# A change to a kernel

A Trainium2 kernel in raw Bass. Each change is traced through the code before it is run; then its result is given, and at the end why.

## The inputs

From the reference program:

~~~python
kernel_name = 'mk_rec_standalone_d1_rec_r8_4e0ca1'
~~~

The reference program's inputs, by name, type and shape:

~~~text
r_x: int32 [32, 2048]
L0_rec_emb_v: float32 [12500, 64]
L0_rec_at_w: float32 [64, 64]
L0_rec_at_b: float32 [64]
L0_rec_at_h: float32 [64, 1]
L0_rec_p: float32 [64, 1]
L0_rec_w0: float32 []
L0_rec_w1: float32 [12500, 1]
~~~

## The kernel

This version passes the check below. Lines that stand in the diff are not repeated here, as marked.

~~~python
from contextlib import ExitStack
import concourse.bass as bass
from concourse import mybir
FIELDS, BATCH, EMB, HID, VOCAB = 32, 2048, 64, 64, 12500
QUARTERS = 4
NB = BATCH // QUARTERS
NM = NB // QUARTERS
FILL_M = 4
FILLS = NM // FILL_M
GROUP = FILL_M * QUARTERS
TILES = 2 * FILL_M
GATHERS = 2 * TILES
# ... lines 13 to 39 stand in the diff
            return ctx.enter_context(nc.sbuf_tensor(name, shape, dt))
        def ps(name, shape):
            return ctx.enter_context(nc.psum_tensor(name, shape, fp32))
        def sem(name):
            return ctx.enter_context(nc.semaphore(name))
        w_sb = sb("w_sb", [128, HID])
# ... lines 46 to 51 stand in the diff
        zeros = sb("zeros", [128, COLS], bf16)
        upper = sb("upper", [128, FIELDS])
        jrow_i = sb("jrow_i", [128, FIELDS], int32)
        prow_i = sb("prow_i", [128, 1], int32)
        bits_i = sb("bits_i", [128, 4], int32)
        row_i = sb("row_i", [128, 1])
        row_q = sb("row_q", [128, 1])
        pick_Q = sb("pick_Q", [128, QUARTERS])
        pick = sb("pick", [128, QUARTERS, 2 * QUARTERS - 1])
        idx_raw = sb("idx_raw", [128, NB], int32)
        idx = sb("idx", [128, NB], uint32)
# ... lines 63 to 105 stand in the diff
        w1_kept = sem("w1_kept")
        v_ready = sem("v_ready")
        pv_ready = sem("pv_ready")
        x_ready = sem("x_ready")
        z_ready = sem("z_ready")
        hid_ready = sem("hid_ready")
        scored = sem("scored")
        gram_ready = sem("gram_ready")
        gram_masked = sem("gram_masked")
        prod_ready = sem("prod_ready")
        part_ready = sem("part_ready")
        sigmoid_loaded = sem("sigmoid_loaded")
        logit_ready = sem("logit_ready")
        y_ready = sem("y_ready")
        y_stored = sem("y_stored")
        block = ctx.enter_context(nc.Block())
        def over_fills(eng, fill):
            fill(0, 0, True, False)
            with eng.Fori(1, FILLS - 2, 2) as t:
                fill(t, 1, False, False)
                fill(t + 1, 0, False, False)
            fill(FILLS - 1, (FILLS - 1) % 2, False, True)
        def gathered(t, parity):
            return 16 * GATHERS // 2 * (t - parity)
        @block.sync
        def _(sp):
            for q in range(QUARTERS):
# ... lines 133 to 152 stand in the diff
        @block.gpsimd
        def _(pool):
            nc.gpsimd.iota(prow_i[:, :], pattern=[[0, 1]], base=0, channel_multiplier=1)
            nc.gpsimd.iota(jrow_i[:, :], pattern=[[1, FIELDS]], base=0, channel_multiplier=0).then_inc(iotas_ready, 1)
            nc.gpsimd.memset(ident[:, :], 0.0).then_inc(ident_cleared, 1)
            pool.wait_ge(ident_cleared, 1)
            nc.gpsimd.affine_select(out=ident[:, :], in_=ident[:, :], compare_op=ALU.not_equal, fill=1.0, base=0,
                                    pattern=[[-1, 128]], channel_multiplier=1).then_inc(ident_ready, 1)
            def gather(t, parity, source):
                stage = idx_stage[parity]
                nc.gpsimd.tensor_copy(stage[:, :, :],
                                      idx[:, :].rearrange("p (a m) -> p a m", a=QUARTERS)[:, :, bass.ds(t * FILL_M, FILL_M)]
                                      ).then_inc(idx_staged, 1)
                pool.wait_ge(idx_staged, t + 1)
                pool.nop(nofuse=True)
                for g in range(2):
                    for m in range(FILL_M):
# ... lines 170 to 180 stand in the diff
                        at = bass.IndirectOffsetOnAxis(ap=idx[:, Q * NM + n:Q * NM + n + 1], axis=0)
# ... lines 182 to 199 stand in the diff
                refill(t + 1, 1)
            gather_w1(0)
            gather_w1(1)
        @block.vector
        def _(dve):
            dve.wait_ge(idx_loaded, 16 * QUARTERS)
            for k, (m0, m1) in enumerate(((0, FILL_M), (FILL_M, NM))):
                raws, wrap, total, ok = [z[:, :].rearrange("p (a m) -> p a m", a=QUARTERS)[:, :, m0:m1]
                                         for z in (idx_raw, idx_wrap, idx_sum, idx)]
                nc.vector.tensor_scalar(wrap, raws, 0.0, float(VOCAB), ALU.is_lt, ALU.mult).then_inc(idx_chain, 1)
                dve.wait_ge(idx_chain, 2 * k + 1)
                nc.vector.tensor_tensor(total, raws, wrap, ALU.add).then_inc(idx_chain, 1)
                dve.wait_ge(idx_chain, 2 * k + 2)
                nc.vector.tensor_scalar(ok, total, 0.0, float(VOCAB - 1), ALU.max, ALU.min).then_inc(idx_ready, 1)
            nc.vector.memset(zeros[:, :], 0.0)
            nc.vector.memset(score_w[:, :, :], 0.0).then_inc(score_w_cleared, 1)
            nc.vector.memset(pick[:, :, :], 0.0).then_inc(mask_chain, 1)
            dve.wait_ge(iotas_ready, 1)
            dve.wait_ge(mask_chain, 1)
            for Q in range(QUARTERS):
                nc.vector.memset(pick[32 * Q:32 * Q + 32, Q, QUARTERS - 1:QUARTERS], 1.0)
            nc.vector.tensor_scalar(bits_i[:, 0:1], prow_i[:, :], 15, 1, ALU.bitwise_and, ALU.logical_shift_left)
            nc.vector.tensor_scalar(bits_i[:, 1:2], prow_i[:, :], 4, 1, ALU.logical_shift_right, ALU.bitwise_and)
            nc.vector.tensor_scalar(bits_i[:, 2:3], prow_i[:, :], 4, 2, ALU.logical_shift_right, ALU.bitwise_and)
            nc.vector.tensor_scalar(bits_i[:, 3:4], prow_i[:, :], 6, None, ALU.logical_shift_right).then_inc(mask_chain, 1)
            dve.wait_ge(mask_chain, 2)
            nc.vector.tensor_tensor(row_i[:, :], bits_i[:, 0:1], bits_i[:, 1:2], ALU.add)
            nc.vector.tensor_tensor(row_q[:, :], bits_i[:, 2:3], bits_i[:, 3:4], ALU.add).then_inc(mask_chain, 1)
# ... lines 228 to 233 stand in the diff
                rng = slice(64 * half, 64 * half + 64)
                for slot in range(FIELDS // 2):
# ... lines 236 to 308 stand in the diff
                lo, hi = half * 64, half * 64 + 64
                nc.scalar.dma_start(pcol[lo:hi, :], p).then_inc(small_loaded, 16)
                nc.scalar.dma_start(bias[lo:hi, :], at_b.rearrange("(h o) -> h o", o=1)).then_inc(small_loaded, 16)
                nc.scalar.dma_start(hcol[lo:hi, :], at_h).then_inc(small_loaded, 16)
            nc.scalar.dma_start(w0_sb[:, :], w0.to_broadcast([QUARTERS, 1])).then_inc(small_loaded, 16)
            for half in range(2):
# ... lines 315 to 442 stand in the diff
                for q in range(QUARTERS):
                    for Q in range(QUARTERS):
                        nc.tensor.matmul(by_q[:, q, :], pick[:, q, QUARTERS - 1 - Q:2 * QUARTERS - 1 - Q],
# ... lines 446 to 452 stand in the diff
                                        start=False, stop=True, skip_group_check=True)
            last.then_inc(logit_ready, 1)
_INS = ["r_x", "L0_rec_emb_v", "L0_rec_at_w", "L0_rec_at_b", "L0_rec_at_h", "L0_rec_p", "L0_rec_w0", "L0_rec_w1"]
def kernel(**inputs):
    import numpy as _np
    import concourse.bacc as _bacc
    from concourse import mybir as _mybir
    from concourse.bass_utils import run_bass_kernel_spmd as _run
    nc = _bacc.Bacc("TRN2", target_bir_lowering=False, num_devices=1)
    arrays, args = {}, []
    for name in _INS:
        a = _np.ascontiguousarray(inputs[name])
        if a.ndim == 0:
            a = a.reshape(1, 1)
        arrays[f"in_{name}_dram"] = a
        args.append(nc.dram_tensor(f"in_{name}_dram", a.shape, _mybir.dt.from_np(a.dtype), kind="ExternalInput").ap())
    out = nc.dram_tensor("out_dram", (BATCH, 1), _mybir.dt.float32, kind="ExternalOutput").ap()
    afm_kernel(nc, *args, out)
    r = _run(nc, [arrays], core_ids=[0])
    return r.results[0]["out_dram"]
~~~

## The check

Each version is built for the chip and then run in the instruction-level simulator with its race detector on. The run must end, and the outputs must be finite and agree with the reference within bounds. A version can fail by a data race, a semaphore race, a deadlock, NaN or inf, wrong values, a read of memory that it has not written, or a refusal by the build. The simulator fills memory that was never written with NaN and refuses most reads of bytes that still belong to an earlier tile.

## Change 1, to the kernel above

~~~diff
--- before.py
+++ after.py
@@ -13,27 +13,35 @@
 STEPS = FIELDS // 4
 ROUNDS = 2 * STEPS
 COLS = GROUP * FIELDS
-ORDER = [(s, g) for four in (0, 4) for g in range(2) for s in range(four, four + 4)]
-SCORED_AFTER = {7: (0, 1), 9: (2, 3), 15: (4, 5)}
-LAST_STEPS, LAST_AFTER = (6, 7), 1
-GRAMS_AFTER = (3, 5, 11, 13)
-BATCHES = 4
-X_SLOTS, Z_SLOTS, H_SLOTS = 8, 2, 8
+TURN_BEFORE = 8
+SCORED_AFTER = {3: (-1, (6, 7)), 7: (0, (0, 1)), 11: (0, (2, 3)), 15: (0, (4, 5))}
+LAST_STEPS = (6, 7)
+X_SLOTS, H_SLOTS, Z_SLOTS = 4, 4, 3
 ROW = EMB + 1
-EMB_AT, W1_AT = (1, 0), (0, EMB)
+W1_AT, EMB_AT = 0, 1
 TAB_ROWS = VOCAB // 128
 TAB_TAIL = VOCAB - 128 * TAB_ROWS
-JOINS = ((0, 48), (48, TAB_ROWS))
+HALF_ROWS = ((0, TAB_ROWS // 2), (TAB_ROWS // 2, TAB_ROWS))
 def segments(s):
     n = FIELDS - 1 - 2 * s
-    return [(s, FIELDS - n, n, 0), (STEPS * 2 - 1 - s, n, FIELDS - n, GROUP * n)]
+    return [(s, FIELDS - n, n, 0), (STEPS * 2 - 1 - s, n, FIELDS - n, 2 * GROUP * n)]
+def z_slot(r):
+    return (r if r < TURN_BEFORE else r + 1) % Z_SLOTS
+TURN_SLOT = TURN_BEFORE % Z_SLOTS
+FIRST_TURN_SLOT = 2
+def z_before(r):
+    if r == 2:
+        return -3
+    if r < 2:
+        return r - 2
+    return r - 2 if TURN_BEFORE <= r < TURN_BEFORE + 2 else r - 3
 def afm_kernel(nc, r_x, emb_v, at_w, at_b, at_h, p, w0, w1, out):
     fp32, bf16 = mybir.dt.float32, mybir.dt.bfloat16
     int32, uint32 = mybir.dt.int32, mybir.dt.uint32
     ALU = mybir.AluOpType
     ACT = mybir.ActivationFunctionType
     AX = mybir.AxisListType
-    table = [nc.dram_tensor(f"table{half}", (VOCAB, ROW), fp32, kind="Internal").ap() for half in range(2)]
+    table = nc.dram_tensor("table", (VOCAB, ROW), fp32, kind="Internal").ap()
     ctx = ExitStack()
     with ctx:
         def sb(name, shape, dt=fp32):
@@ -46,6 +54,7 @@
         bias = sb("bias", [128, 1])
         hcol = sb("hcol", [128, 1])
         pcol = sb("pcol", [128, 1])
+        pmask = sb("pmask", [128, 2])
         w0_sb = sb("w0_sb", [QUARTERS, 1])
         ident = sb("ident", [128, 128])
         score_w = sb("score_w", [128, FIELDS // 2, FIELDS])
@@ -63,43 +72,41 @@
         idx_stage = [sb(f"idx_stage{i}", [128, QUARTERS, FILL_M], uint32) for i in range(2)]
         raw = sb("raw", [128, TAB_ROWS, EMB])
         raw_w1 = sb("raw_w1", [128, TAB_ROWS])
-        joined = [sb(f"joined{half}", [128, TAB_ROWS, ROW]) for half in range(2)]
-        tail = sb("tail", [TAB_TAIL, ROW + 1])
+        joined = sb("joined", [128, TAB_ROWS, ROW])
+        tail = sb("tail", [TAB_TAIL, ROW])
         rows = [sb(f"rows{i}", [128, TILES, 2, ROW]) for i in range(2)]
-        V = [sb(f"V{i}", [128, 2, GROUP, FIELDS]) for i in range(2)]
-        pV = [sb(f"pV{i}", [128, 2, GROUP, 2, 2, FIELDS // 2]) for i in range(2)]
-        X = sb("X", [128, X_SLOTS, 2, COLS])
-        H = sb("H", [128, H_SLOTS, 2, COLS])
-        gram = sb("gram", [128, GROUP, FIELDS])
+        V = [sb(f"V{i}", [128, 2 * GROUP, FIELDS]) for i in range(2)]
+        pV = sb("pV", [128, 2 * GROUP, 2, 2, FIELDS // 2])
+        X = sb("X", [128, X_SLOTS, 2, 2 * COLS])
+        H = sb("H", [128, H_SLOTS, 2, 2 * COLS])
+        gram = [sb(f"gram{i}", [128, GROUP, FIELDS]) for i in range(2)]
         prod = sb("prod", [128, GROUP, FIELDS])
-        idx_wrap, idx_sum = [z[:, :, :].rearrange("p b j -> p (b j)") for z in (gram, prod)]
+        idx_wrap, idx_sum = [z[:, :, :].rearrange("p b j -> p (b j)") for z in (gram[0], prod)]
         part = sb("part", [128, FILLS * GROUP])
         w1_all = sb("w1_all", [128, QUARTERS, NM])
         y_sb = sb("y_sb", [QUARTERS, QUARTERS, NM])
         warm = sb("warm", [QUARTERS, 1])
         Z = ps("Z", [128, Z_SLOTS, 2, COLS])
-        S = ps("S", [128, GROUP, FIELDS])
-        G = ps("G", [128, GROUP, FIELDS])
-        TR = ps("TR", [128, 2, COLS])
-        logit = TR[0:QUARTERS, 0, :]
+        SG = [ps(f"SG{i}", [128, GROUP, FIELDS]) for i in range(2)]
+        logit = SG[0][0:QUARTERS, :, :].rearrange("a b j -> a (b j)")
         idx_loaded = sem("idx_loaded")
         idx_chain = sem("idx_chain")
         idx_ready = sem("idx_ready")
         idx_staged = sem("idx_staged")
-        raw_loaded = sem("raw_loaded")
+        raw_loaded = [sem(f"raw_loaded{k}") for k in range(2)]
         tail_loaded = sem("tail_loaded")
-        rows_joined = [sem(f"rows_joined{half}") for half in range(2)]
-        table_stored = [sem(f"table_stored{half}") for half in range(2)]
+        rows_joined = [sem(f"rows_joined{k}") for k in range(2)]
+        table_stored = sem("table_stored")
         small_loaded = sem("small_loaded")
         iotas_ready = sem("iotas_ready")
         mask_chain = sem("mask_chain")
         consts_ready = sem("consts_ready")
-        pv_cleared = sem("pv_cleared")
+        pmask_ready = sem("pmask_ready")
         score_w_cleared = sem("score_w_cleared")
         ident_cleared = sem("ident_cleared")
         ident_ready = sem("ident_ready")
         w1_first = sem("w1_first")
-        first_rows = [sem(f"first_rows{g}") for g in range(2)]
+        first_rows = sem("first_rows")
         second_rows = sem("second_rows")
         rows_gathered = [sem(f"rows_gathered{i}") for i in range(2)]
         rows_turned = sem("rows_turned")
@@ -133,20 +140,19 @@
                 sp.dma_start(idx_raw[q * FIELDS:(q + 1) * FIELDS, :],
                              r_x[:, q * NB:(q + 1) * NB]).then_inc(idx_loaded, 16)
             main = 128 * TAB_ROWS
-            sp.dma_start(raw[:, :, :], emb_v[0:main, :].rearrange("(p r) k -> p r k", p=128)).then_inc(raw_loaded, 16)
-            sp.dma_start(raw_w1[:, :], w1[0:main, :].rearrange("(p r) o -> p (r o)", p=128)).then_inc(raw_loaded, 16)
-            sp.dma_start(tail[:, 1:1 + EMB], emb_v[main:VOCAB, :]).then_inc(tail_loaded, 16)
-            for c in (0, 1 + EMB):
-                sp.dma_start(tail[:, c:c + 1], w1[main:VOCAB, :]).then_inc(tail_loaded, 16)
-            sp.wait_ge(tail_loaded, 48)
-            for half in range(2):
-                sp.dma_start(table[half][main:VOCAB, :], tail[:, half:half + ROW]).then_inc(table_stored[half], 16)
-            for k, (r0, r1) in enumerate(JOINS):
-                for half in range(2):
-                    sp.wait_ge(rows_joined[half], 2 * (k + 1))
-                    sp.dma_start(table[half][0:main, :].rearrange("(p r) k -> p (r k)", p=128)[:, r0 * ROW:r1 * ROW],
-                                 joined[half][:, r0:r1, :].rearrange("p r k -> p (r k)")
-                                 ).then_inc(table_stored[half], 16)
+            for k, (r0, r1) in enumerate(HALF_ROWS):
+                sp.dma_start(raw[:, r0:r1, :],
+                             emb_v[0:main, :].rearrange("(p r) k -> p r k", p=128)[:, r0:r1, :]).then_inc(raw_loaded[k], 16)
+                sp.dma_start(raw_w1[:, r0:r1],
+                             w1[0:main, :].rearrange("(p r) o -> p (r o)", p=128)[:, r0:r1]).then_inc(raw_loaded[k], 16)
+            sp.dma_start(tail[:, EMB_AT:EMB_AT + EMB], emb_v[main:VOCAB, :]).then_inc(tail_loaded, 16)
+            sp.dma_start(tail[:, W1_AT:W1_AT + 1], w1[main:VOCAB, :]).then_inc(tail_loaded, 16)
+            sp.wait_ge(tail_loaded, 32)
+            sp.dma_start(table[main:VOCAB, :], tail[:, :]).then_inc(table_stored, 16)
+            for k, (r0, r1) in enumerate(HALF_ROWS):
+                sp.wait_ge(rows_joined[k], 2)
+                sp.dma_start(table[0:main, :].rearrange("(p r) k -> p (r k)", p=128)[:, r0 * ROW:r1 * ROW],
+                             joined[:, r0:r1, :].rearrange("p r k -> p (r k)")).then_inc(table_stored, 16)
             sp.wait_ge(y_ready, 1)
             sp.dma_start(out.rearrange("(q a m) o -> a q (m o)", q=QUARTERS, a=QUARTERS), y_sb[:, :, :]).then_inc(y_stored, 16)
             sp.wait_ge(y_stored, 16)
@@ -170,11 +176,10 @@
                         for half in range(2):
                             at = bass.IndirectOffsetOnAxis(ap=stage[:, 2 * half + g, m:m + 1], axis=0)
                             joint = source is table
-                            c0, c1 = (0, ROW) if joint else (EMB_AT[half], EMB_AT[half] + EMB)
-                            arrived = rows_gathered[parity] if joint else (first_rows[g], second_rows)[t]
-                            pool.indirect_dma_start(out=rows[parity][:, g * FILL_M + m, half, c0:c1], out_offset=None,
-                                                    in_=source[half] if joint else source,
-                                                    in_offset=at).then_inc(arrived, 16)
+                            c0 = W1_AT if joint else EMB_AT
+                            arrived = rows_gathered[parity] if joint else (first_rows, second_rows)[t]
+                            pool.indirect_dma_start(out=rows[parity][:, g * FILL_M + m, half, c0:ROW], out_offset=None,
+                                                    in_=source, in_offset=at).then_inc(arrived, 16)
             def gather_w1(t):
                 for Q in range(QUARTERS):
                     for n in range(t * FILL_M, (t + 1) * FILL_M):
@@ -182,18 +187,17 @@
                         pool.indirect_dma_start(out=w1_all[:, Q, n:n + 1], out_offset=None, in_=w1,
                                                 in_offset=at).then_inc(w1_first, 16)
             def refill(t, parity):
-                pool.wait_ge(rows_turned, 2 * (t - 1))
+                pool.wait_ge(rows_turned, t - 1)
                 pool.wait_ge(w1_kept, 2 * (t - 3))
                 gather(t, parity, table)
             pool.wait_ge(idx_ready, 1)
             gather(0, 0, emb_v)
             pool.wait_ge(idx_ready, 2)
             gather(1, 1, emb_v)
+            pool.wait_ge(rows_turned, 1)
+            pool.wait_ge(table_stored, 16 * 3)
+            gather(2, 0, table)
             pool.wait_ge(rows_turned, 2)
-            for half in range(2):
-                pool.wait_ge(table_stored[half], 16 * (1 + len(JOINS)))
-            gather(2, 0, table)
-            pool.wait_ge(rows_turned, 4)
             gather(3, 1, table)
             with pool.Fori(4, FILLS - 1, 2) as t:
                 refill(t, 0)
@@ -228,6 +232,7 @@
             dve.wait_ge(mask_chain, 3)
             nc.vector.tensor_scalar(upper[:, :], jrow_i[:, :], row_i[:, :], None, ALU.is_gt)
             nc.vector.tensor_scalar(pick_Q[:, :], jrow_i[:, 0:QUARTERS], row_q[:, :], None, ALU.is_equal).then_inc(mask_chain, 1)
+            nc.vector.memset(pmask[:, :], 0.0).then_inc(mask_chain, 1)
             dve.wait_ge(small_loaded, 16 * 9)
             dve.wait_ge(score_w_cleared, 1)
             for half in range(2):
@@ -236,73 +241,75 @@
                     c = half * (FIELDS // 2) + slot
                     last = nc.vector.tensor_copy(score_w[rng, slot, c:c + 1], hcol[rng, :])
             last.then_inc(consts_ready, 1)
-            for parity in range(2):
-                nc.vector.memset(pV[parity][:, :, :, :, :, :], 0.0).then_inc(pv_cleared, 1)
-            dve.wait_ge(mask_chain, 4)
-            def pair_sums(t, r):
-                if r == 4:
-                    dve.wait_ge(gram_ready, t + 1)
-                    nc.vector.tensor_tensor(gram[:, :, :], G[:, :, :],
-                                            upper[:, :].unsqueeze(1).to_broadcast([128, GROUP, FIELDS]),
-                                            ALU.mult).then_inc(gram_masked, 1)
-                if r == 5:
-                    dve.wait_ge(gram_masked, t + 1)
-                    dve.wait_ge(scored, BATCHES * (t + 1))
-                    nc.vector.tensor_tensor(prod[:, :, :], S[:, :, :], gram[:, :, :], ALU.mult).then_inc(prod_ready, 1)
-                if r == 6:
-                    dve.wait_ge(prod_ready, t + 1)
-                    nc.vector.tensor_reduce(part[:, bass.ds(t * GROUP, GROUP)], prod[:, :, :], AX.X, ALU.add
-                                            ).then_inc(part_ready, 1)
-            def join(r0, r1):
-                dve.wait_ge(raw_loaded, 32)
-                nc.vector.tensor_copy(joined[0][:, r0:r1, W1_AT[0]], raw_w1[:, r0:r1]).then_inc(rows_joined[0], 1)
-                nc.vector.tensor_copy(joined[0][:, r0:r1, EMB_AT[0]:EMB_AT[0] + EMB], raw[:, r0:r1, :]
-                                      ).then_inc(rows_joined[0], 1)
+            dve.wait_ge(mask_chain, 5)
+            for half in range(2):
+                rng = slice(64 * half, 64 * half + 64)
+                last = nc.vector.tensor_copy(pmask[rng, half:half + 1], pcol[rng, :])
+            last.then_inc(pmask_ready, 1)
+            def mask_gram(t, parity):
+                dve.wait_ge(gram_ready, t + 1)
+                shape = [128, GROUP, FIELDS - 1]
+                nc.vector.tensor_tensor(gram[parity][:, :, 1:FIELDS], SG[parity][:, :, 1:FIELDS],
+                                        upper[:, 1:FIELDS].unsqueeze(1).to_broadcast(shape), ALU.mult
+                                        ).then_inc(gram_masked, 1)
+            def weigh(t, parity):
+                dve.wait_ge(gram_masked, t + 1)
+                dve.wait_ge(scored, STEPS * (t + 1))
+                nc.vector.tensor_tensor(prod[:, :, 1:FIELDS], SG[parity][:, :, 1:FIELDS], gram[parity][:, :, 1:FIELDS],
+                                        ALU.mult).then_inc(prod_ready, 1)
+            def sum_pairs(t):
+                dve.wait_ge(prod_ready, t + 1)
+                nc.vector.tensor_reduce(part[:, bass.ds(t * GROUP, GROUP)], prod[:, :, 1:FIELDS], AX.X, ALU.add
+                                        ).then_inc(part_ready, 1)
+            def join(k):
+                r0, r1 = HALF_ROWS[k]
+                dve.wait_ge(raw_loaded[k], 32)
+                nc.vector.tensor_copy(joined[:, r0:r1, W1_AT], raw_w1[:, r0:r1]).then_inc(rows_joined[k], 1)
+                nc.vector.tensor_copy(joined[:, r0:r1, EMB_AT:EMB_AT + EMB], raw[:, r0:r1, :]).then_inc(rows_joined[k], 1)
             def products(t, parity, first, last):
-                for r, (s, g) in enumerate(ORDER):
-                    n = ROUNDS * t + r
-                    if r in (0, 4):
-                        dve.wait_ge(v_ready, 2 * t + g + 1)
-                    if not first or r >= X_SLOTS:
-                        dve.wait_ge(z_ready, n + 1 - X_SLOTS)
+                dve.wait_ge(v_ready, t + 1)
+                for s in range(STEPS):
+                    if s == 4:
+                        mask_gram(t, parity)
+                    if s == 5 and not first:
+                        weigh(t - 1, 1 - parity)
+                    if s == 6 and not first:
+                        sum_pairs(t - 1)
+                    if not first or s >= X_SLOTS:
+                        dve.wait_ge(z_ready, ROUNDS * t + 2 * (s - X_SLOTS + 1))
                     for slot, j0, nj, c0 in segments(s):
-                        shape = [128, 2, GROUP, nj]
-                        vj = V[parity][:, g, :, j0:FIELDS].unsqueeze(1).to_broadcast(shape)
-                        vi = V[parity][:, g, :, 2 * slot:2 * slot + 2].rearrange("p b c -> p c b")
-                        xo = X[:, r % X_SLOTS, :, c0:c0 + GROUP * nj].rearrange("p c (b j) -> p c b j", j=nj)
-                        last_one = nc.vector.tensor_tensor(xo, vj, vi.unsqueeze(3).to_broadcast(shape), ALU.mult)
-                    last_one.then_inc(x_ready, 1)
-                    if not first:
-                        pair_sums(t - 1, r)
-            for part_of_table in JOINS:
-                join(*part_of_table)
+                        shape = [128, 2, 2 * GROUP, nj]
+                        vj = V[parity][:, :, j0:FIELDS].unsqueeze(1).to_broadcast(shape)
+                        vi = V[parity][:, :, 2 * slot:2 * slot + 2].rearrange("p b c -> p c b")
+                        xo = X[:, s % X_SLOTS, :, c0:c0 + 2 * GROUP * nj].rearrange("p c (b j) -> p c b j", j=nj)
+                        nc.vector.tensor_tensor(xo, vj, vi.unsqueeze(3).to_broadcast(shape), ALU.mult).then_inc(x_ready, 1)
+            join(0)
             over_fills(dve, products)
-            for r in (4, 5, 6):
-                pair_sums(FILLS - 1, r)
+            weigh(FILLS - 1, (FILLS - 1) % 2)
+            sum_pairs(FILLS - 1)
         @block.scalar
         def _(act):
-            def keep_v(t, parity, first, g):
-                act.wait_ge(rows_turned, 2 * t + g + 1)
-                if g == 0 and not first:
+            def keep_v(t, parity, slot, first):
+                act.wait_ge(rows_turned, t + 1)
+                if not first:
                     act.wait_ge(x_ready, ROUNDS * (t - 1))
                     act.wait_ge(gram_ready, t - 1)
-                nc.scalar.copy(V[parity][:, g, :, :], TR[:, g, :].rearrange("p (b f) -> p b f", f=FIELDS)
+                nc.scalar.copy(V[parity][:, :, :], Z[:, slot, :, :].rearrange("p g (b f) -> p (g b) f", f=FIELDS)
                                ).then_inc(v_ready, 1)
-            def keep_pv(parity, g):
+            def keep_pv(t, parity, half):
+                act.wait_ge(v_ready, t + 1)
+                if half == 0 and not (isinstance(t, int) and t == 0):
+                    act.wait_ge(gram_ready, t)
+                nc.scalar.activation(pV[:, :, half, :, :], V[parity][:, :, :].rearrange("p b (i c) -> p b c i", c=2),
+                                     ACT.Copy, scale=pmask[:, half:half + 1]).then_inc(pv_ready, 1)
+            def join(k):
+                r0, r1 = HALF_ROWS[k]
+                act.wait_ge(raw_loaded[k], 32)
+                nc.scalar.copy(joined[:, r0:r1, W1_AT], raw_w1[:, r0:r1]).then_inc(rows_joined[k], 1)
+                nc.scalar.copy(joined[:, r0:r1, EMB_AT:EMB_AT + EMB], raw[:, r0:r1, :]).then_inc(rows_joined[k], 1)
+            def keep_w1(t, parity):
                 for half in range(2):
-                    k = slice(64 * half, 64 * half + 64)
-                    nc.scalar.activation(pV[parity][k, g, :, half, :, :],
-                                         TR[k, g, :].rearrange("p (b i c) -> p b c i", c=2, i=FIELDS // 2),
-                                         ACT.Copy, scale=pcol[k, 0:1]).then_inc(pv_ready, 1)
-            def join(r0, r1):
-                act.wait_ge(raw_loaded, 32)
-                nc.scalar.copy(joined[1][:, r0:r1, W1_AT[1]], raw_w1[:, r0:r1]).then_inc(rows_joined[1], 1)
-                nc.scalar.copy(joined[1][:, r0:r1, EMB_AT[1]:EMB_AT[1] + EMB], raw[:, r0:r1, :]
-                               ).then_inc(rows_joined[1], 1)
-            def keep_w1(t, parity):
-                flat = rows[parity][:, :, :, :].rearrange("p t h k -> p t (h k)")
-                for half in range(2):
-                    src = flat[:, :, half * (2 * ROW - 1)].rearrange("p (g m) -> p g m", g=2)
+                    src = rows[parity][:, :, half, W1_AT].rearrange("p (g m) -> p g m", g=2)
                     nc.scalar.copy(w1_all[:, 2 * half:2 * half + 2, bass.ds(t * FILL_M, FILL_M)], src
                                    ).then_inc(w1_kept, 1)
             for half in range(2):
@@ -315,128 +322,118 @@
                 nc.scalar.dma_start(w_sb[64 * half:64 * half + 64, :], at_w).then_inc(small_loaded, 16)
             act.wait_ge(small_loaded, 16 * 9)
             nc.scalar.activation(warm[:, :], w0_sb[:, :], ACT.Sigmoid).then_inc(sigmoid_loaded, 1)
-            for part_of_table in JOINS:
-                join(*part_of_table)
-            act.wait_ge(pv_cleared, 2)
-            keep_v(0, 0, True, 0)
-            keep_pv(0, 0)
+            join(1)
+            keep_v(0, 0, FIRST_TURN_SLOT, True)
+            act.wait_ge(pmask_ready, 1)
+            for half in range(2):
+                keep_pv(0, 0, half)
             def relus(t, parity, first, last):
-                for r, (s, g) in enumerate(ORDER):
-                    n = ROUNDS * t + r
-                    if first and r == 3:
-                        keep_v(0, 0, True, 1)
-                        keep_pv(0, 1)
-                    act.wait_ge(z_ready, n + 1)
-                    if r >= H_SLOTS:
-                        act.wait_ge(scored, BATCHES * t + (1 if s % 4 < 2 else 2))
-                    elif not first:
-                        act.wait_ge(scored, BATCHES * t + (-1 if s % 4 < 2 else 0))
-                    nc.scalar.activation(H[:, r % H_SLOTS, :, :], Z[:, r % Z_SLOTS, :, :], ACT.Relu,
-                                         bias=bias[:, 0:1]).then_inc(hid_ready, 1)
+                for r in range(ROUNDS):
                     if not last:
                         if r == 8:
-                            keep_v(t + 1, 1 - parity, first, 0)
-                            keep_v(t + 1, 1 - parity, first, 1)
-                        if r == 15:
-                            keep_pv(1 - parity, 0)
-                            keep_pv(1 - parity, 1)
-                        if r == 15 and not first:
+                            keep_v(t + 1, 1 - parity, TURN_SLOT, first)
+                        if r == 10:
+                            keep_pv(t + 1, 1 - parity, 0)
+                        if r == 12 and not first:
                             keep_w1(t + 1, 1 - parity)
+                        if r == 14:
+                            keep_pv(t + 1, 1 - parity, 1)
+                    s, u = divmod(r, 2)
+                    act.wait_ge(z_ready, ROUNDS * t + r + 1)
+                    if u == 0 and (not first or s >= H_SLOTS):
+                        act.wait_ge(scored, STEPS * t + s - H_SLOTS + 1)
+                    nc.scalar.activation(H[:, s % H_SLOTS, :, COLS * u:COLS * u + COLS], Z[:, z_slot(r), :, :], ACT.Relu,
+                                         bias=bias[:, 0:1]).then_inc(hid_ready, 1)
             over_fills(act, relus)
             act.wait_ge(logit_ready, 1)
             nc.scalar.activation(y_sb[:, :, :].rearrange("a q m -> a m q"), logit.rearrange("a (m q) -> a m q", q=QUARTERS),
                                  ACT.Sigmoid, bias=w0_sb[:, 0:1]).then_inc(y_ready, 1)
         @block.tensor
         def _(pe):
-            def turn(t, parity, groups=(0, 1)):
-                embs = rows[parity][:, :, :, :].rearrange("p t h k -> p t (h k)")
+            def turn(t, parity, slot):
                 if isinstance(t, int) and t == 0:
-                    pe.wait_ge(first_rows[groups[0]], 16 * GATHERS // 2)
+                    pe.wait_ge(first_rows, 16 * GATHERS)
                 elif isinstance(t, int) and t == 1:
                     pe.wait_ge(second_rows, 16 * GATHERS)
                 else:
                     pe.wait_ge(rows_gathered[parity], gathered(t, parity))
-                for g in groups:
+                pe.nop(nofuse=True)
+                for g in range(2):
                     for m in range(FILL_M):
-                        last = nc.tensor.transpose(TR[:, g, 128 * m:128 * m + 128],
-                                                   embs[:, g * FILL_M + m, 1:1 + 2 * EMB], ident[:, :])
-                    last.then_inc(rows_turned, 1)
+                        for lo in (0, 64):
+                            for half in range(2):
+                                last = nc.tensor.matmul(Z[64 * half:64 * half + 64, slot, g, 128 * m + lo:128 * m + lo + 64],
+                                                        rows[parity][lo:lo + 64, g * FILL_M + m, half, EMB_AT:EMB_AT + EMB],
+                                                        ident[lo:lo + 64, lo:lo + 64], start=True, stop=True)
+                last.then_inc(rows_turned, 1)
             def keep_busy(n):
                 for _ in range(n):
-                    nc.tensor.matmul(S[0:32, :, :], zeros[:, 0:32], zeros[:, :].rearrange("p (b j) -> p b j", j=FIELDS),
+                    nc.tensor.matmul(SG[1][0:32, :, :], zeros[:, 0:32], zeros[:, :].rearrange("p (b j) -> p b j", j=FIELDS),
                                      start=True, stop=True)
             def hidden(t, r, first):
-                n = ROUNDS * t + r
-                pe.wait_ge(x_ready, n + 1)
-                if not first or r >= Z_SLOTS:
-                    pe.wait_ge(hid_ready, n + 1 - Z_SLOTS)
+                pe.wait_ge(x_ready, ROUNDS * t + r + 1)
+                if r == TURN_BEFORE + 2:
+                    pe.wait_ge(v_ready, t + 2)
+                elif not first or r >= Z_SLOTS:
+                    pe.wait_ge(hid_ready, ROUNDS * t + z_before(r) + 1)
                 pe.nop(nofuse=True)
+                s, u = divmod(r, 2)
                 for half in range(2):
                     k = slice(64 * half, 64 * half + 64)
                     for par in range(2):
-                        last = nc.tensor.matmul(Z[64 * par:64 * par + 64, r % Z_SLOTS, half, :], w_sb[k, :],
-                                                X[k, r % X_SLOTS, par, :], start=True, stop=True)
+                        last = nc.tensor.matmul(Z[64 * par:64 * par + 64, z_slot(r), half, :], w_sb[k, :],
+                                                X[k, s % X_SLOTS, par, COLS * u:COLS * u + COLS], start=True, stop=True)
                 last.then_inc(z_ready, 1)
-            def clear_scores(t, first):
-                if not first:
-                    pe.wait_ge(prod_ready, t)
-                for Q in range(QUARTERS):
-                    nc.tensor.matmul(S[32 * Q:32 * Q + 32, :, :], zeros[:, 0:32],
-                                     zeros[:, :].rearrange("p (b j) -> p b j", j=FIELDS), start=True, stop=False)
-            def scores(t, steps):
-                r_last = ORDER.index((steps[-1], 1))
-                pe.wait_ge(hid_ready, ROUNDS * t + r_last + 1)
-                for s, (slot, j0, nj, c0) in [(s, piece) for s in steps for piece in segments(s)]:
+            def scores(t, parity, s):
+                pe.wait_ge(hid_ready, ROUNDS * t + 2 * s + 2)
+                if s == 0:
+                    pe.wait_ge(gram_masked, t + 1)
+                for slot, j0, nj, c0 in segments(s):
                     for g in range(2):
                         for half in range(2):
                             at = 32 * (2 * g + half)
-                            hid = H[:, ORDER.index((s, g)) % H_SLOTS, half, c0:c0 + GROUP * nj]
-                            last = nc.tensor.matmul(S[at:at + 32, :, j0:FIELDS],
-                                                    score_w[:, slot, :],
+                            hid = H[:, s % H_SLOTS, half, c0 + g * GROUP * nj:c0 + (g + 1) * GROUP * nj]
+                            last = nc.tensor.matmul(SG[parity][at:at + 32, :, j0:FIELDS], score_w[:, slot, :],
                                                     hid.rearrange("p (b j) -> p b j", j=nj),
-                                                    start=False, stop=(s == STEPS - 1 and c0 > 0))
+                                                    start=(s == 0 and c0 == 0), stop=(s == STEPS - 1 and c0 > 0),
+                                                    skip_group_check=True)
                 last.then_inc(scored, 1)
-            def grams(t, parity, first, r):
-                if r == min(GRAMS_AFTER):
-                    pe.wait_ge(pv_ready, 4 * t + 4)
-                    if not first:
-                        pe.wait_ge(gram_masked, t)
-                    pe.nop(nofuse=True)
-                at = GRAMS_AFTER.index(r) * GROUP // len(GRAMS_AFTER)
-                for b in range(at, at + GROUP // len(GRAMS_AFTER)):
+            def grams(t, parity):
+                pe.wait_ge(pv_ready, 2 * t + 2)
+                if not (isinstance(t, int) and t <= 1):
+                    pe.wait_ge(prod_ready, t - 1)
+                for b in range(GROUP):
                     for g in range(2):
-                        last = nc.tensor.matmul(G[64 * g:64 * g + 64, b, :],
-                                                pV[parity][:, g, b, :, :, :].rearrange("p h c i -> p (h c i)"),
-                                                V[parity][:, g, b, :], start=(b == 0), stop=(b == GROUP - 1),
-                                                skip_group_check=True)
-                if r == max(GRAMS_AFTER):
-                    last.then_inc(gram_ready, 1)
+                        for half in range(2):
+                            at = 32 * (2 * g + half)
+                            last = nc.tensor.matmul(SG[parity][at:at + 32, b, :],
+                                                    pV[:, g * GROUP + b, half, :, :].rearrange("p c i -> p (c i)"),
+                                                    V[parity][:, g * GROUP + b, :], start=(b == 0), stop=(b == GROUP - 1),
+                                                    skip_group_check=True)
+                last.then_inc(gram_ready, 1)
             pe.wait_ge(ident_ready, 1)
             pe.wait_ge(consts_ready, 1)
             pe.wait_ge(small_loaded, 16 * 9)
-            turn(0, 0, (0,))
+            turn(0, 0, FIRST_TURN_SLOT)
             keep_busy(8)
+            grams(0, 0)
             def products(t, parity, first, last):
                 for r in range(ROUNDS):
+                    if r == TURN_BEFORE and not last:
+                        pe.wait_ge(hid_ready, ROUNDS * t + z_before(r) + 0)
+                        turn(t + 1, 1 - parity, TURN_SLOT)
                     hidden(t, r, first)
-                    if first and r == 3:
-                        turn(0, 0, (1,))
-                        keep_busy(8)
-                    if r == 8 and not last:
-                        pe.wait_ge(pv_ready, 4 * t + 4)
-                        turn(t + 1, 1 - parity)
                     if r in SCORED_AFTER:
-                        if r == min(SCORED_AFTER):
-                            clear_scores(t, first)
-                        scores(t, SCORED_AFTER[r])
-                    if r == 10 and last:
-                        linear_term()
-                    if r == LAST_AFTER and not first:
-                        scores(t - 1, LAST_STEPS)
-                    if r in GRAMS_AFTER:
-                        grams(t, parity, first, r)
+                        back, steps = SCORED_AFTER[r]
+                        for s in steps:
+                            if back == 0:
+                                scores(t, parity, s)
+                            elif not first:
+                                scores(t - 1, 1 - parity, s)
+                    if r == ROUNDS - 1 and not last:
+                        grams(t + 1, 1 - parity)
             def linear_term():
-                pe.wait_ge(pv_ready, 4 * FILLS)
+                pe.wait_ge(prod_ready, FILLS - 1)
                 pe.wait_ge(w1_first, 2 * 16 * GATHERS)
                 pe.wait_ge(w1_kept, 2 * (FILLS - 2))
                 by_q = logit.rearrange("a (m q) -> a q m", q=QUARTERS)
@@ -446,7 +443,9 @@
                                          w1_all[:, Q, :], start=(q == 0 and Q == 0), stop=False,
                                          skip_group_check=True)
             over_fills(pe, products)
-            scores(FILLS - 1, LAST_STEPS)
+            linear_term()
+            for s in LAST_STEPS:
+                scores(FILLS - 1, (FILLS - 1) % 2, s)
             for done, c0, c1 in ((FILLS - 1, 0, GROUP * (FILLS - 1)), (FILLS, GROUP * (FILLS - 1), GROUP * FILLS)):
                 pe.wait_ge(part_ready, done)
                 last = nc.tensor.matmul(logit[:, c0:c1], pick_Q[:, :], part[:, c0:c1],
~~~

### Trace

1. The diff, in order.
- Constants: ORDER goes; X_SLOTS 4, H_SLOTS 4, Z_SLOTS 3; new `z_slot`, `z_before`, TURN_SLOT = 2, FIRST_TURN_SLOT = 2. One `table` instead of two.
- Buffers: `pmask` is new; `joined`, `pV` become single; X and H steps hold 1024 columns; `gram` is doubled; TR, S, G become SG[0], SG[1]; `logit` lies in SG[0].
- Semaphores: raw_loaded and rows_joined per half of the table, one table_stored, one first_rows, pmask_ready.
- Sync: loads, joins and stores by halves of the table.
- Pool: one table source; new rows_turned counts.
- Vector: pmask, mask_gram, weigh, sum_pairs, and products by step.
- Scalar: keep_v from Z, keep_pv from V, relus by round.
- Tensor: `turn` by matmul into Z, `hidden`, `scores`, `grams`, `linear_term`.

2. Sizes. NB = 512, NM = 128, FILLS = 32, GROUP = 16, COLS = 512, ROUNDS = 16. Z takes 3 × 2 banks of 2 KiB, and SG takes two, which gives 8 of 8 banks. X stays 4·2·1024·4 = 32 KiB and H the same; joined halves and pV shrinks, so SBUF falls.

3. Table. Each raw_loaded[k] gets two loads, 32, and both joiners wait for 32. DVE joins half 0 and ACT half 1, each giving rows_joined[k] = 2. Stores: tail, half 0, half 1 make 48, and Pool waits `16 * 3`. The tail's two loads fill all 65 columns before its store. Closed.

4. Gathers. Rows from emb_v fill columns 1..64, and the matmuls read only `EMB_AT:EMB_AT + EMB`. Column 0 of fills 0 and 1 is not read, since keep_w1 starts at t+1 = 2. Does gather(4) overwrite rows still in use? It waits rows_turned 3 (fills 0..2) and w1_kept 2 (fill 2). keep_w1 runs 30 times with two increments, 60 = 2·(FILLS − 2). first_rows 256 and gathered(2, 0) = 256 match 16 gathers of 16.

5. Masks. mask_chain: pick 1, bits 2, row_q 3, pick_Q 4, pmask memset 5; DVE waits 5 before copying pcol into pmask. ACT waits pmask_ready before reading. Every byte of pmask is set.

6. X. Each step adds two to x_ready. For round (s, u), PE waits x_ready 16t + 2s + u + 1. With u = 0 only the first segment is certain: at s = 7 it covers 2·16·17 = 544 columns, above 512. At s = 0 it covers 992. Slot reuse: s = 4 waits z_ready 16t + 2, so rounds 0 and 1 have read slot 0; s = 0 of a later fill waits 16t − 6, the end of round 9 before. Both are exact.

7. Z slots. Rounds 0..7 use 0,1,2,0,1,2,0,1; the turn uses 2; rounds 8..15 use 0,1,2,0,1,2,0,1. Is the turn's `+ 0` one short? Slot 2 was last used by round 5, and z_before(8) = 6, so the wait is hid_ready 16t + 6, exactly after round 5's relu. Round 8 follows round 6, round 9 follows round 7, and round 2 of the next fill follows round 13: z_before gives 6, 7, −3. At the first fill, round 2 has no hid wait, but x_ready 3 implies that DVE passed v_ready 1, so keep_v(0) has left slot 2.

8. H and scores. Relu of s = 4 waits scored 8t + 1, which PE gives after hidden round 7. Relu of s = 2 waits 8t − 1, given by scores(t−1, 6) after round 3. Neither needs a later relu. In SG the s = 0 first segment starts each quadrant with columns 1..31, after `gram_masked` t+1; DVE reads only columns 1..31, so the leftover gram column does not matter. grams(t+1) waits prod_ready t, so that SG bank has been weighed. linear_term waits prod_ready 31, so SG[0] (fill 30) is free.

9. V and pV. keep_v(t+1) waits x_ready 16t and gram_ready t, which covers the last readers of that V. keep_pv(t+1) half 0 waits gram_ready t+1, and half 1 follows on ACT. The pV and V operands are 128 rows by 32 columns, written in full.

10. `turn` writes one bank from row tiles lo = 0 and lo = 64 on the same partitions: `Z[64 * half:64 * half + 64, slot, g, 128 * m + lo:...]`. Could they collide? The Trainium skill (PSUM) says that different row tiles may not access one bank at the same time and that software must order them; here nothing between the matmuls does. `hidden` differs: its two row tiles go to different banks through `half`. Whether the simulator flags this is not shown. The risk stays open.

11. The wait on v_ready. `hidden` has
`if r == TURN_BEFORE + 2: pe.wait_ge(v_ready, t + 2)`, and it takes no `last` argument. v_ready is raised only in keep_v: once for fill 0, then once under `if not last` at r == 8 for t+1.
- t = 0: round 10 needs 2; keep_v(0) and keep_v(1) give 2.
- t = 15: needs 17; keep_v(0..16) give 17.
- t = 31, last: needs 33. ACT skips keep_v at r == 8, so only keep_v(0..31) have run: 32.
Can anything else raise it? No other `.then_inc(v_ready, ...)` occurs; DVE and the other waits only read it. over_fills runs fill 31 with products calling `hidden(t, r, first)` for all 16 rounds, so round 10 is reached. PE then waits for 33 for ever.

12. What follows the stop. ACT waits for z_ready of round 10 of fill 31, namely 16·31 + 11 = 507, while PE has given 506. DVE can finish products but then stops at scored 256 in weigh(31). Sync waits y_ready. No other engine can add the missing increment.

13. Weighing. The missing v_ready increment of the last fill is met on every schedule, and the earlier fills' counts all close. The bank sharing of the row tiles in `turn` comes earlier in time but is only possible, depending on whether the simulator treats it as a conflict. The forecast is a hang at round 10 of fill 31, with PE waiting for v_ready 33 against 32.

Verdict before the run: it deadlocks (chance of passing: 3 in 100).

### Result

The version failed with a data race.

~~~text
PsumBankConflict: PSUM bank conflict (core 0): PE WRITE(Z) and the earlier PE WRITE(Z) both use PSUM bank 4, partitions 0-31, and nothing orders them: the earlier instruction is PE instruction #1 and engine PE is only synchronized with PE instructions through #0. PSUM collision: two Tensor Engine matmuls from different row tiles (stationary operands at SBUF partitions 0 and 64, tiling mode 64x64) write the same PSUM bank quadrant (partitions 0-63 and 0-63) without ordering. The PE array runs different row tiles of one tiling mode concurrently; on trn2 this is NRT error 1004 (PSUM_COLLISION) at 4 or more fp32 columns per matmul and silently wrong sums at 1-2 columns.
Prior Instruction I-1134 :  PE Matmult out=[dt.float32@Z_set+2048:[[3072, 64], [1, 64]]] in=[dt.float32@ident_set:[[128, 64], [1, 64]], dt.float32@rows0_set+1:[[1040, 64], [1, 64]]] start_tensor_calc=True stop_tensor_calc=True tile_size=(64, 64) tile_position=(0, 0) 
Current Instruction I-1136 :  PE Matmult out=[dt.float32@Z_set+2112:[[3072, 64], [1, 64]]] in=[dt.float32@ident_set+8256:[[128, 64], [1, 64]], dt.float32@rows0_set+66561:[[1040, 64], [1, 64]]] start_tensor_calc=True stop_tensor_calc=True tile_size=(64, 64) tile_position=(64, 0) 
~~~

## Trying a fix

Step 10 found this: I-1134 and I-1136 are `turn` matmuls from row tiles 0 and 64, writing Z+2048 and Z+2112, both bank 4. One 128-row contraction per half removes the second row tile. Step 11's missing v_ready 33 needs `last` in `hidden`.

~~~diff
--- before.py
+++ after.py
@@ -361,9 +361,8 @@
                 for g in range(2):
                     for m in range(FILL_M):
-                        for lo in (0, 64):
-                            for half in range(2):
-                                last = nc.tensor.matmul(Z[64 * half:64 * half + 64, slot, g, 128 * m + lo:128 * m + lo + 64],
-                                                        rows[parity][lo:lo + 64, g * FILL_M + m, half, EMB_AT:EMB_AT + EMB],
-                                                        ident[lo:lo + 64, lo:lo + 64], start=True, stop=True)
+                        for half in range(2):
+                            last = nc.tensor.matmul(Z[64 * half:64 * half + 64, slot, g, 128 * m:128 * m + 128],
+                                                    rows[parity][:, g * FILL_M + m, half, EMB_AT:EMB_AT + EMB],
+                                                    ident[:, :], start=True, stop=True)
                 last.then_inc(rows_turned, 1)
             def keep_busy(n):
@@ -371,7 +370,7 @@
                     nc.tensor.matmul(SG[1][0:32, :, :], zeros[:, 0:32], zeros[:, :].rearrange("p (b j) -> p b j", j=FIELDS),
                                      start=True, stop=True)
-            def hidden(t, r, first):
+            def hidden(t, r, first, last_fill):
                 pe.wait_ge(x_ready, ROUNDS * t + r + 1)
-                if r == TURN_BEFORE + 2:
+                if r == TURN_BEFORE + 2 and not last_fill:
                     pe.wait_ge(v_ready, t + 2)
                 elif not first or r >= Z_SLOTS:
@@ -423,5 +422,5 @@
                         pe.wait_ge(hid_ready, ROUNDS * t + z_before(r) + 0)
                         turn(t + 1, 1 - parity, TURN_SLOT)
-                    hidden(t, r, first)
+                    hidden(t, r, first, last)
                     if r in SCORED_AFTER:
                         back, steps = SCORED_AFTER[r]
~~~

Every `turn` matmul now uses all 128 rows, with only column tiles 0 and 64 on disjoint partitions, and the identity yields the same 128 columns. In fill 31, round 10 falls to `z_before(10)` = 7 and waits for hid_ready 504, which covers round 5, the last user of slot 2. No count or space changes. The remaining risk is a third fault in the left-out lines or another count, since the run stopped at its first matmuls. Chance of passing: 86 in 100.

The patched version passed the check.

The pass confirms that the two edits together are enough under the check, and nothing was run on a chip. The patch cures the collision: each `turn` matmul contracts all 128 partitions, so there is a single row tile. What it gives up is the split at `lo`, and with it any overlap of row tiles. The `and not last_fill` guard closes step 11's count by the code; no run tested it alone.

## Why change 1 failed

The rule that decides the case is in the Trainium skill (PSUM): different row tiles may not write one bank and quadrant at the same time, and software has to order them. Queue order alone is not enough. The fault is real on a chip too: the skill gives error 1004 at four or more fp32 columns, and here each matmul writes 64.

Before the change these lines used `nc.tensor.transpose` with the full `ident[:, :]`, so one row tile covered all the rows and no such pair existed.

The trace in hindsight. Step 10 had the lines and the rule, then stopped at "Whether the simulator flags this is not shown", and step 13 called the conflict "only possible". Yet nothing in the loop waits between the matmuls, so the pair is unordered on every schedule. The check runs with the race detector on, and a data race is among the failures it lists. `turn(0, 0, FIRST_TURN_SLOT)` also comes before every `hidden`, long ahead of fill 31, so it is met first.

Step 11's fault stands by the code: at the last fill `pe.wait_ge(v_ready, t + 2)` asks for 33 against 32 increments. The failing run stopped before reaching it, and the patched version no longer makes that wait there, so no run showed the hang. Steps 7 and 8 hold on recount.

To carry over. When matmuls or transposes of one tiling mode use different row tiles of the PE array and would write the same PSUM bank and quadrant, give each row tile's output its own PSUM bank, or order the writes with a semaphore wait or an explicit drain. Where two such writes of one tiling mode share a bank and quadrant and only queue order stands between them, forecast a failure at the first such pair.
